# A change to a kernel

A Trainium2 kernel in raw Bass. Each change is traced through the code before it is run; then its result is given, and at the end why.

## The inputs

From the reference program:

~~~python
kernel_name = 'mk_conv_preact_d2_conv_nchw256_r2_909901'
_drawn_inputs = setup_inputs
def setup_inputs(seed: int=0):
    np.random.seed(seed)
    _w = jnp.asarray
    def _rec_inputs():
        import jax
        import jax.numpy as jnp
        _gk = jax.random.key(seed)
        x = -0.000125 + 0.9999 * jax.random.normal(jax.random.fold_in(_gk, 1), (2, 128, 128, 128), jnp.float32)
        return x
    x = _rec_inputs()
    def _L0_conv_setup():
        import jax, jax.numpy as jnp
        import numpy as np
        DIM = 128
        NUM_HEADS = 16
        WS = 8
        key = jax.random.key(seed)
        ks = jax.random.split(key, 6)
        B, C, H, W = (2, DIM, 128, 128)
        std = 1.0 / np.sqrt(C)
        x = jax.random.normal(ks[0], (B, C, H, W), dtype=jnp.float32)
        ac_w = jax.random.normal(ks[1], (C,), dtype=jnp.float32) * std
        ac_b = jax.random.normal(ks[2], (C,), dtype=jnp.float32) * 0.01
        qkv_w = jax.random.normal(ks[3], (3 * C, C), dtype=jnp.float32) * std
        proj_w = jax.random.normal(ks[4], (C, C), dtype=jnp.float32) * std
        proj_b = jax.random.normal(ks[5], (C,), dtype=jnp.float32) * 0.01
        return {'x': x, 'ac_w': ac_w, 'ac_b': ac_b, 'qkv_w': qkv_w, 'proj_w': proj_w, 'proj_b': proj_b}
    _L0_conv_all = _L0_conv_setup()
    _L0_conv_in = {k: v for k, v in _L0_conv_all.items() if k in ('ac_w', 'ac_b', 'qkv_w', 'proj_w', 'proj_b')}
    del _L0_conv_all
    def _L1_conv_setup():
        import jax, jax.numpy as jnp
        import numpy as np
        key = jax.random.key(seed)
        k1, k2, k3 = jax.random.split(key, 3)
        B, C, H, Wd = (16, 128, 56, 56)
        inp = jax.random.normal(k1, (B, C, H, Wd), dtype=jnp.float32)
        W = jax.random.normal(k2, (C, C, 3, 3), dtype=jnp.float32) / np.sqrt(C * 9)
        bias = jax.random.uniform(k3, (C, 1, 1), dtype=jnp.float32)
        return {'inp': inp, 'W': W, 'bias': bias}
    _L1_conv_all = _L1_conv_setup()
    _L1_conv_in = {k: v for k, v in _L1_conv_all.items() if k in ('W', 'bias')}
    del _L1_conv_all
    return {'x': x, 'L0_conv_ac_w': _L0_conv_in['ac_w'], 'L0_conv_ac_b': _L0_conv_in['ac_b'], 'L0_conv_qkv_w': _L0_conv_in['qkv_w'], 'L0_conv_proj_w': _L0_conv_in['proj_w'], 'L0_conv_proj_b': _L0_conv_in['proj_b'], 'L1_conv_W': _L1_conv_in['W'], 'L1_conv_bias': _L1_conv_in['bias']}
def setup_inputs(seed=0):
    import zlib
    import numpy as np
    out = dict(_drawn_inputs(seed))
    spreads = {}
    factors = {'L0_conv_ac_b': 40.345, 'L0_conv_proj_b': 5.661}
    for name, (base, spread) in spreads.items():
        noise = np.random.default_rng([zlib.crc32(name.encode()), seed]).standard_normal(out[name].shape)
        drawn = base * np.exp(spread * noise) if base else spread * noise
        out[name] = jnp.asarray(drawn.astype(out[name].dtype))
    for name, factor in factors.items():
        out[name] = (out[name] * factor).astype(out[name].dtype)
    return out
~~~

## The kernel

This version passes the check below. Parts that the changes do not touch are left out, as marked.

~~~python
from contextlib import ExitStack
import concourse.bass as bass
from concourse import mybir
F32 = mybir.dt.float32
F16 = mybir.dt.float16
ALU = mybir.AluOpType
ACT = mybir.ActivationFunctionType
AX = mybir.AxisListType
P = 128
BATCH = 2
C = 128
SIDE = 128
PIX = SIDE * SIDE
HEADS, HD, WS = 16, 8, 8
WIN = WS * WS
GROUPS, GC = 32, 4
EPS = 1e-5
UW = 8
UT = UW * WIN
UCOL = UW * WS
ACROSS = SIDE // UCOL
UNITS = PIX // UT
HG, HJ = 4, 4
PAIRS = UW // 2
PARTS = 3
ROWS = HJ * HD * PARTS
MROWS = 2 * HJ
HP = HEADS // 2
VC = 4 * HD
BUFS = 3
G_MAX = 6.0
PAIR_MAX = 4096.0
# ... lines 33 to 35 left out
CROWS = 8
CUNITS = SIDE // CROWS
HALO = CROWS + 2
WIDE = SIDE + 2
TAPS = 9
CHUNK = 4
AHEAD = 4
# ... lines 43 to 48 stand in the diff
            return ctx.enter_context(nc.sbuf_tensor(name, shape, dt))
        img = sb("img", [P, SIDE, SIDE])
        q_stack = sb("q_stack", [P, BUFS, HG, UT], F16)
        k_stack = sb("k_stack", [P, BUFS, HG, HJ, UT], F16)
        v_ext = sb("v_ext", [P, BUFS, UW, HP, VC])
# ... lines 54 to 60 left out
        ident = sb("ident", [P, P])
        share = sb("share", [P, P])
        ones = sb("ones", [2, P])
        vecs = sb("vecs", [P, 4])
        st = sb("st", [P, UNITS, 6])
        sc = sb("sc", [P, 24])
        cf = sb("cf", [P, 12])
# ... lines 68 to 76 stand in the diff
        probs = part(1024, 2 * 512).rearrange("p (s t) -> p s t", s=2)
# ... lines 78 to 88 stand in the diff
        c_out = [part(4096 + i * 1024, 1024).rearrange("p (r c) -> p r c", r=CROWS) for i in range(2)]
        raw_qkv = part(0, 384).rearrange("p (t c) -> p t c", t=3)
        raw_proj = part(384, 256).rearrange("p (a c r) -> p a c r", a=2, c=4)
        raw_conv = part(640, C * TAPS).rearrange("p (i k) -> p i k", k=TAPS)
        ps = ctx.enter_context(nc.psum_tensor("ps", [P, 8, 512], F32))
        S_B, ST_B, PV_B, GA, GB = 0, 2, 4, 6, 7
        m4 = sb("m4", [P, HJ])
        names = {}
        def sem(name, per=1):
            s = ctx.enter_context(nc.semaphore(name))
            names[name] = (s, per)
            return s
        aff_done = sem("aff_done"); gpre_done = sem("gpre_done"); g32_done = sem("g32_done")
        g_hi_done = sem("g_hi_done", 2); g_lo_done = sem("g_lo_done", 2)
        q_done = sem("q_done"); k_done = sem("k_done"); v_done = sem("v_done", 2)
# ... lines 104 to 150 stand in the diff
            with eng.Fori(0, (CUNITS - 4) // 2) as t:
                one(t * 2 + 1, 1, False, False)
                one(t * 2 + 2, 0, False, False)
            for t in range(CUNITS - 3, CUNITS):
                one(t, t % 2, False, t == CUNITS - 1)
        def key_major(row, by_window=False):
            if by_window:
                return row.rearrange("p (w k) -> p k w", w=UW)
            return row.rearrange("p (k w) -> p k w", w=UW)
        def peeled(i, k):
            return isinstance(i, int) and i == k
        def before_last(t):
            return 1 if peeled(t, CUNITS - 2) else 0
        def v_heads(bank, parity):
# ... lines 165 to 171 stand in the diff
            sp.dma_start(raw_qkv, qkv_w.rearrange("(t d) c -> d t c", t=3)).then_inc(w_in, 16)
            for a in range(2):
                sp.dma_start(raw_proj[:, a, :, 0:2 * HD], proj_w[:, a * 64:(a + 1) * 64].rearrange("o (c r) -> o c r", r=16)).then_inc(w_in, 16)
            sp.dma_start(raw_conv, conv_w.rearrange("o i h w -> o i (h w)")).then_inc(w_in, 16)
            for i, v in enumerate((ac_w, ac_b, proj_b)):
                sp.dma_start(vecs[:, i:i + 1], v.rearrange("(c a) -> c a", a=1)).then_inc(w_in, 16)
# ... lines 178 to 183 stand in the diff
                    if "B" in on:
                        d, mb = n + 2, (m + 2) % BUFS
                        after(sp, stack_in, d - 1)
                        for s in (q_lo_done, q_hi_done, k_hi_done, k_lo_done):
                            after(sp, s, d)
                        both = stackd[mb].rearrange("a r s t -> r a s t")
                        sp.dma_start(both[:, :, 0:2, :], qk[:, :, :].rearrange("p (a s) t -> p a s t", s=2)).then_inc(qk_sent, 16)
                        sp.dma_start(both[:, :, 2, :], qk[:, 1:3, :]).then_inc(qk_sent, 16)
                        after(sp, qk_sent, d)
# ... lines 193 to 198 stand in the diff
                            sp.dma_start(k_stack[n_r * j:n_r * j + n_r, mb, :, j, :], k_rows[j]).then_inc(stack_in, 16)
                    if "C" in on:
                        d, mb = n + 1, (m + 1) % BUFS
                        after(sp, m_in, d - 1)
                        after(sp, m_hi_done, d)
                        after(sp, m_lo_done, d)
                        sp.dma_start(maxd[mb], m_pair[:, :, :]).then_inc(m_sent, 16)
                        after(sp, m_sent, d)
                        after(sp, st_done, d - BUFS)
                        sp.dma_start(q_stack[ROWS:ROWS + MROWS, mb, :, :].rearrange("r g (p t) -> r (g p) t", p=PAIRS),
                                     maxd[mb].rearrange("(a j) s t -> (j s) a t", j=HJ)).then_inc(m_in, 16)
                iterations(sp, b, one)
                def conv_one(t, par, top, bottom):
                    n = t + b * CUNITS
                    row = t * CROWS
# ... lines 214 to 229 left out
        def _(pool):
# ... lines 231 to 243 left out
            g.affine_select(out=ident[:, :], in_=ident[:, :], compare_op=ALU.not_equal, fill=1.0,
                            base=0, pattern=[[-1, P]], channel_multiplier=1).then_inc(pool_set, 1)
            pool.wait_ge(pool_set, 7)
            sv = share[:, :].rearrange("p (a c) -> p a c", c=GC)
            g.affine_select(out=sv, in_=sv, compare_op=ALU.is_ge, fill=0.0,
                            base=0, pattern=[[-GC, GROUPS], [0, GC]], channel_multiplier=1).then_inc(pool_set, 1)
            pool.wait_ge(pool_set, 8)
            mv = m4[ROWS:P, :]
            g.affine_select(out=mv, in_=mv, compare_op=ALU.is_ge, fill=0.0,
                            base=0, pattern=[[-2, HJ]], channel_multiplier=1).then_inc(pool_set, 1)
            pool.wait_ge(pool_set, 9)
            g.affine_select(out=sv, in_=sv, compare_op=ALU.is_ge, fill=0.0,
                            base=GC - 1, pattern=[[GC, GROUPS], [0, GC]], channel_multiplier=-1).then_inc(pool_set, 1)
            pool.wait_ge(pool_set, 10)
            g.affine_select(out=mv, in_=mv, compare_op=ALU.is_ge, fill=0.0,
                            base=1, pattern=[[2, HJ]], channel_multiplier=-1).then_inc(pool_set, 1)
            pool.wait_ge(pool_set, 11)
            g.memset(k_stack[:, :, :, :, :].bitcast(F32), 0.0).then_inc(pool_set, 1)
# ... lines 262 to 287 stand in the diff
                    after(pool, cev_done, n)
                    g.tensor_tensor(c_out[par][:, :, :], c_out[par][:, :, :],
                                    img[:, bass.ds(t * CROWS, CROWS), :], ALU.add).then_inc(cadd_done, 1)
                conv_units(pool, b, conv_one)
        @block.scalar
        def _(act):
            a = nc.scalar
            for n in COUNTED:
                s, per = names[n]
                act.sem_inc(s, AHEAD * per)
# ... lines 298 to 300 left out
            act.wait_ge(pe_step, 3)
            a.copy(w_hi[:, :, :], ps[:, 0, 0:3 * P].rearrange("p (t d) -> p t d", t=3)).then_inc(act_step, 1)
            act.wait_ge(pe_step, 4)
            a.copy(pw[:, :, :], ps[:, 1, 0:2 * P].rearrange("p (t d) -> p t d", t=2)).then_inc(act_step, 1)
            for j in range(3):
                k0, k1 = 4 * j, min(4 * j + 4, TAPS)
                act.wait_ge(pe_step, 5 + j)
# ... lines 308 to 313 stand in the diff
                        after(act, st_done, n, w + 1)
# ... lines 315 to 347 stand in the diff
                            act.wait_ge(coef_ready, 2 * b + 1)
# ... lines 349 to 369 stand in the diff
                    n = t + b * CUNITS
                    def high(t, n, par, r0, r1):
                        after(act, conv_done, n - 2)
                        a.activation(cx_hi[par][:, r0:r1, 1:1 + SIDE], img[:, bass.ds(t * CROWS - 1 + r0, r1 - r0), :],
                                     ACT.Identity, scale=cf[:, C_SLOPE:C_SLOPE + 1], bias=cf[:, C_OFF:C_OFF + 1]).then_inc(chi_done, 1)
                    if top:
                        act.wait_ge(coef_ready, 2 * b + 2)
# ... lines 377 to 379 left out
                    for c in range(2):
                        after(act, conv_done, n, c + 1)
                        after(act, out_done, n - 2)
                        a.activation(c_out[par][:, CHUNK * c:CHUNK * c + CHUNK, :],
                                     ps[:, 2 * par + c, :].rearrange("p (r c) -> p r c", r=CHUNK), ACT.Identity,
                                     scale=ws[:, R_CONV:R_CONV + 1], bias=vecs[:, 3:4]).then_inc(cev_done, 1)
                conv_units(act, b, conv_one)
        @block.vector
        def _(dve):
            v = nc.vector
            chain = [0]
            def link(ins):
                chain[0] += 1
                ins.then_inc(dve_step, 1)
                dve.wait_ge(dve_step, chain[0])
            dve.wait_ge(w_in, 16 * 8)
            v.tensor_reduce(am[:, 0:1], raw_qkv, AX.XY, ALU.max, apply_absolute_value=True).then_inc(amax_done, 1)
            v.tensor_reduce(am[:, 1:2], raw_conv, AX.XY, ALU.max, apply_absolute_value=True).then_inc(amax_done, 1)
            dve.wait_ge(pe_step, 1)
            link(v.tensor_reduce(am[0:2, 2:3], ps[0:2, 0, 0:P], AX.X, ALU.max))
            dve.wait_ge(pool_set, 7)
            v.tensor_scalar(am[0:2, 4:6], ident[0:2, 0:2], am[0:2, 2:3], None, ALU.mult).then_inc(diag_done, 1)
            dve.wait_ge(pe_step, 2)
            link(v.tensor_scalar(am[:, 6:8], ps[:, 0, 0:2], TINY, None, ALU.max))
            link(v.reciprocal(ws[:, 6:8], am[:, 6:8]))
            for col, src, f in ((S_QKV, ws[:, 6:7], QKV_SCALE), (S_CONV, ws[:, 7:8], CONV_SCALE),
                                (R_QKV, am[:, 6:7], 1.0 / QKV_SCALE), (R_CONV, am[:, 7:8], 1.0 / CONV_SCALE)):
# ... lines 407 to 412 stand in the diff
            for i in range(UNITS):
                dve.wait_ge(x_in[i // 8], 16)
                last = v.bn_stats(st[:, i, :], flat[:, i * UT:(i + 1) * UT])
            link(last)
            def norm(k):
# ... lines 418 to 420 left out
                v.bn_aggr(sc[:, 0:2], st[:, :, :].rearrange("p u s -> p (u s)")).then_inc(aggr_done, 1)
# ... lines 422 to 425 left out
                v.tensor_tensor(dev, t1, var, ALU.add).then_inc(dev_done, 1)
                dve.wait_ge(gvar_done, k + 1)
                v.tensor_scalar(gv, ps[:, GA, 1:2], EPS, None, ALU.add).then_inc(var_done, 1)
# ... lines 429 to 436 left out
            for c in range(3):
                if c == 0:
                    dve.wait_ge(act_step, 1)
                    link(v.tensor_tensor(w_lo[:, :, :], ps[:, 0, 0:3 * P].rearrange("p (t d) -> p t d", t=3), w_hi[:, :, :], ALU.subtract))
                k0, k1 = 4 * c, min(4 * c + 4, TAPS)
# ... lines 442 to 448 stand in the diff
            for b in range(BATCH):
                gm, r, t0, t1 = norm(2 * b)
                link(v.tensor_tensor(t0, r, vecs[:, 0:1], ALU.mult))
                link(v.tensor_tensor(t1, t0, gm, ALU.mult))
                link(v.tensor_tensor(sc[:, 9:10], vecs[:, 1:2], t1, ALU.subtract))
                link(v.tensor_tensor(cf[:, A_SLOPE:A_SLOPE + 1], t0, r, ALU.mult))
                link(v.tensor_tensor(cf[:, A_OFF:A_OFF + 1], sc[:, 9:10], r, ALU.mult))
                v.tensor_copy(cf[:, A_MEAN:A_MEAN + 1], gm).then_inc(coef_ready, 1)
# ... lines 457 to 474 stand in the diff
                            if p == 0 and h == 0:
                                after(dve, mt_done, n)
                            v.tensor_reduce(m_all[:, 0, 2 * h:2 * h + 2, p, :],
                                            ps[:, S_B + h, :].rearrange("p (g j k) -> p g j k", g=2, k=WIN), AX.X,
                                            ALU.max).then_inc(max_done, 1)
# ... lines 480 to 500 stand in the diff
                        after(dve, g32_done, n + 2)
                        v.scalar_tensor_tensor(out=gpre.rearrange("p (r c) -> p r c", r=WS),
                                               in0=img[:, bass.ds(row, WS), bass.ds(col, UCOL)],
# ... lines 504 to 524 stand in the diff
                gm, r, t0, t1 = norm(2 * b + 1)
                link(v.tensor_copy(cf[:, C_SLOPE:C_SLOPE + 1], r))
                link(v.tensor_tensor(t0, gm, r, ALU.mult))
                v.tensor_scalar(cf[:, C_OFF:C_OFF + 1], t0, -1.0, None, ALU.mult).then_inc(coef_ready, 1)
                dve.wait_ge(coef_ready, 2 * b + 2)
                for buf in cx_hi + cx_lo:
                    v.memset(buf[:, :, 0:WIDE:WIDE - 1], 0.0).then_inc(pads_zero, 1)
                for buf in (cx_hi[0], cx_lo[0]):
                    v.memset(buf[:, 0, 1:1 + SIDE], 0.0).then_inc(pads_zero, 1)
                def conv_one(t, par, top, bottom):
                    n = t + b * CUNITS
                    def low(t, n, par, r0, r1):
                        rows = cx32[:, r0:r1, :]
                        after(dve, clo_done, n - 1)
                        v.tensor_scalar(rows, img[:, bass.ds(t * CROWS - 1 + r0, r1 - r0), :],
                                        cf[:, C_SLOPE:C_SLOPE + 1], cf[:, C_OFF:C_OFF + 1], ALU.mult, ALU.add).then_inc(cx_done, 1)
# ... lines 541 to 566 left out
        def _(pe):
            t_ = nc.tensor
# ... lines 569 to 594 left out
            for b in range(BATCH):
                norm(2 * b)
                def one(i, m, on):
                    n = i + b * UNITS
                    def project(which, bank, event):
                        mb = (m + 2) % BUFS
                        three(ps[:, bank, :], w_hi[:, which, :], w_lo[:, which, :],
                              g_hi[:, mb, :, 0, :], g_lo[:, mb, :, 0, :]).then_inc(event, 1)
                    def v_rows(h):
                        mb = (m + 2) % BUFS
                        bank = GA + h
                        if h == 0:
                            after(pe, q_lo_done, n + 2)
                        else:
                            after(pe, k_lo_done, n + 2)
                        for w in range(4 * h, 4 * h + 4):
                            twice = [g[:, mb, w, :, :].rearrange("p e q -> p (e q)") for g in (g_hi, g_lo)]
# ... lines 612 to 619 stand in the diff
                            after(pe, max_done, n + 1, 2 * p + h - 1)
                            for gg in range(2):
                                for w in range(2):
# ... lines 623 to 630 stand in the diff
                        after(pe, exp_done, n, w - 1)
# ... lines 632 to 639 stand in the diff
                        if w % 4 == 0:
                            after(pe, o_done, n - 1, w // 4 + 1)
                        for hp in range(HP):
                            a, c = hp // 4, hp % 4
                            col = (w % 4) * P + a * WIN
                            mm = t_.matmul(ps[32 * c:32 * c + 32, PV_B + w // 4, col:col + WIN],
                                           v_ext[:, m, w, hp, :], probs[:, w % 2, hp * WIN:(hp + 1) * WIN],
                                           start=True, stop=True)
                        mm.then_inc(pv_done, 1)
                    def output(d):
                        after(pe, o_done, d)
                        for a in range(2):
                            mm = t_.matmul(ps[:, GB, :], pw[:, a, :], o_n[:, :, a, :], start=(a == 0), stop=(a == 1))
                        mm.then_inc(proj_done, 1)
                    if "B" in on:
                        after(pe, g_hi_done, n + 2)
                        after(pe, g_lo_done, n + 2)
                        after(pe, m_lo_done, n)
# ... lines 658 to 690 stand in the diff
                    n = t + b * CUNITS
                    after(pe, chi_done, n)
                    after(pe, clo_done, n)
                    if top:
                        pe.wait_ge(pads_zero, 8 * b + 6)
                    if bottom:
                        pe.wait_ge(pads_zero, 8 * b + 8)
                    for c in range(2):
                        after(pe, cev_done, n - 2, c + 1)
                        for k in range(TAPS):
                            rows = slice(CHUNK * c + k // 3, CHUNK * c + k // 3 + CHUNK)
                            cols = slice(k % 3, k % 3 + SIDE)
                            mm = three(ps[:, 2 * par + c, :], c_hi[:, k, :], c_lo[:, k, :],
                                       cx_hi[par][:, rows, cols], cx_lo[par][:, rows, cols],
                                       first=(k == 0), last=(k == TAPS - 1))
# ... lines 706 to 726 left out
~~~

## The check

Each version is built for the chip and then run in the instruction-level simulator with its race detector on. The run must end, and the outputs must be finite and agree with the reference within bounds. A version can fail by a data race, a semaphore race, a deadlock, NaN or inf, wrong values, a read of memory that it has not written, or a refusal by the build. The simulator fills memory that was never written with NaN and refuses most reads of bytes that still belong to an earlier tile. The race detector takes semaphore waits and drains, with what follows from them, as order. Queue order serves between TensorE's matmuls and transposes, except in the row-tile case below; on another engine it does not order a compute instruction's write after an earlier compute instruction's read, whatever the distance. It also counts as data races, when nothing orders them, two engines on one PSUM bank and 32-partition quadrant, reads included; two matmuls from different row tiles of one tiling mode into one bank and quadrant; and two Pool instructions in which different Q7 cores both read or both write the same 16 partitions, the cores being counted from each operand's start partition. A wait on an engine's compute instruction covers its earlier compute instructions. Most reads of SBUF or PSUM bytes last written under another tensor's name are refused, padding included.

## Change 1, to the kernel above

~~~diff
--- before.py
+++ after.py
@@ -43,6 +43,7 @@
 def build(nc, x, ac_w, ac_b, qkv_w, proj_w, proj_b, conv_w, conv_b, out):
     stackd = nc.dram_tensor("stack_scratch", [BUFS, 2, P, PARTS, UT], F16, kind="Internal").ap()
     maxd = nc.dram_tensor("max_scratch", [BUFS, PAIRS * HEADS, 2, P], F16, kind="Internal").ap()
+    zerod = nc.dram_tensor("zero_scratch", [MROWS, HG, UT], F16, kind="Internal").ap()
     ctx = ExitStack()
     with ctx:
         def sb(name, shape, dt=F32):
@@ -68,9 +69,8 @@
         am = sb("am", [P, 8])
         ws = sb("ws", [P, 8])
         m_all = sb("m_all", [P, 2, HG, PAIRS, HJ])
-        tick = sb("tick", [P, 1])
         m_pair = sb("m_pair", [PAIRS * HEADS, 2, P], F16)
-        work = sb("work", [P, 6912])
+        work = sb("work", [P, 6656])
         def part(at, n):
             return work[:, at:at + n]
         qk = part(0, 1024).bitcast(F16).rearrange("p (s t) -> p s t", s=4)
@@ -78,11 +78,11 @@
         aff = part(2048, 512)
         gpre = part(2560, 512)
         g32 = part(3072, 512)
-        rden = part(3584, 512)
-        rsh = part(4096, 512)
+        sums = part(3584, 512)
+        guess = part(4096, 512)
+        recip = part(6144, 512)
         o_n = part(4608, 1024).rearrange("p (w a q) -> p w a q", w=UW, a=2)
         res = part(5632, 512)
-        n16 = HALO * WIDE
         cx_hi = [part(i * 652, 650).bitcast(F16).rearrange("p (r c) -> p r c", r=HALO) for i in range(2)]
         cx_lo = [part(1304 + i * 652, 650).bitcast(F16).rearrange("p (r c) -> p r c", r=HALO) for i in range(2)]
         cx32 = part(2608, HALO * SIDE).rearrange("p (r c) -> p r c", r=HALO)
@@ -104,47 +104,50 @@
         q_hi_done = sem("q_hi_done"); q_lo_done = sem("q_lo_done")
         k_hi_done = sem("k_hi_done"); k_lo_done = sem("k_lo_done")
         v_even_done = sem("v_even_done", 2); v_odd_done = sem("v_odd_done", 2)
-        qk_sent = sem("qk_sent", 32); stack_in = sem("stack_in", 80)
+        qk_sent = sem("qk_sent", 32); stack_in = sem("stack_in", 96)
         s_done = sem("s_done", 8); max_done = sem("max_done", 8)
         mt_done = sem("mt_done"); m_hi_done = sem("m_hi_done"); m_lo_done = sem("m_lo_done")
         m_sent = sem("m_sent", 16); m_in = sem("m_in", 16)
         st_done = sem("st_done", 8); exp_done = sem("exp_done", 8); pv_done = sem("pv_done", 8)
-        rden_done = sem("rden_done", 2); rsh_done = sem("rsh_done", 2); o_done = sem("o_done", 2)
+        sums_done = sem("sums_done", 2); ln_done = sem("ln_done", 2); guess_done = sem("guess_done", 2)
+        newton_done = sem("newton_done", 2); recip_done = sem("recip_done", 2); o_done = sem("o_done", 2)
         proj_done = sem("proj_done"); res_done = sem("res_done"); x1_done = sem("x1_done")
         bn_done = sem("bn_done")
         chi_done = sem("chi_done"); cx_done = sem("cx_done"); clo_done = sem("clo_done")
         conv_done = sem("conv_done", 2); cev_done = sem("cev_done", 2); cadd_done = sem("cadd_done")
         out_done = sem("out_done", 16); next_in = sem("next_in", 16); nbn_done = sem("nbn_done")
         settled = sem("settled")
-        w_in = sem("w_in"); x_in = [sem(f"x_in{i}") for i in range(4)]
+        zeros_out = sem("zeros_out"); w_in = sem("w_in"); x_in = [sem(f"x_in{i}") for i in range(4)]
         pool_set = sem("pool_set"); pe_step = sem("pe_step"); act_step = sem("act_step")
         dve_step = sem("dve_step"); coef_ready = sem("coef_ready"); pads_zero = sem("pads_zero")
         aggr_done = sem("aggr_done"); gmean_done = sem("gmean_done"); dev_done = sem("dev_done")
         gvar_done = sem("gvar_done"); var_done = sem("var_done"); root_done = sem("root_done")
         amax_done = sem("amax_done"); diag_done = sem("diag_done"); scaled_done = sem("scaled_done")
         COUNTED = [n for n in names if n not in (
-            "settled w_in x_in0 x_in1 x_in2 x_in3 pool_set pe_step act_step dve_step coef_ready pads_zero "
+            "settled zeros_out w_in x_in0 x_in1 x_in2 x_in3 pool_set pe_step act_step dve_step coef_ready pads_zero "
             "amax_done diag_done scaled_done aggr_done gmean_done dev_done gvar_done var_done root_done".split())]
         def after(eng, s, unit, k=None):
             name = next(n for n, (h, _) in names.items() if h is s)
             per = names[name][1]
             eng.wait_ge(s, unit * per + (AHEAD * per + (per if k is None else k)))
             if eng is nc.sync:
-                eng.sem_inc(settled, 1)
+                settle(eng)
+        def settle(eng):
+            eng.sem_inc(settled, 1)
         def pixels(u):
             return (u // ACROSS) * WS, (u % ACROSS) * UCOL
         block = ctx.enter_context(nc.Block())
         def iterations(eng, b, one):
             def active(i):
-                return {s for s, lead in (("G", 3), ("B", 2), ("C", 1), ("D", 0), ("R", -1))
+                return {s for s, lead in (("G", 3), ("B", 2), ("C", 1), ("D", 0), ("R", -1), ("X", -2))
                         if 0 <= i + lead < UNITS}
-            first, turns = 1, (UNITS - 4) // BUFS
+            first, turns = 2, (UNITS - 5) // BUFS
             for i in range(-3, first):
                 one(i, i % BUFS, active(i))
             with eng.Fori(0, turns) as t:
                 for k in range(BUFS):
                     one(t * BUFS + (first + k), (first + k) % BUFS, active(first))
-            for i in range(first + turns * BUFS, UNITS + 1):
+            for i in range(first + turns * BUFS, UNITS + 2):
                 one(i, i % BUFS, active(i))
         def conv_units(eng, b, one):
             one(0, 0, True, False)
@@ -165,7 +168,7 @@
             rows = slice(64 * parity, 64 * parity + 64)
             return ps[rows, bank, :].rearrange("p (w h e d) -> p w h e d", w=4, e=2, d=HD)[:, :, :, parity, :]
         A_SLOPE, A_OFF, A_MEAN, C_SLOPE, C_OFF = 0, 1, 2, 3, 4
-        S_QKV, S_CONV, R_QKV, R_CONV, R_EXP = 0, 1, 2, 3, 4
+        S_QKV, S_CONV, R_QKV, R_CONV, R_EXP, R_RES = 0, 1, 2, 3, 4, 5
         @block.sync
         def _(sp):
             sp.wait_ge(pool_set, 1)
@@ -178,6 +181,9 @@
             sp.dma_start(vecs[:, 3:4], conv_b.rearrange("c a b -> c (a b)")).then_inc(w_in, 16)
             for i in range(4):
                 sp.dma_start(img[:, 32 * i:32 * i + 32, :], x[0, :, 32 * i:32 * i + 32, :]).then_inc(x_in[i], 16)
+            sp.wait_ge(pool_set, 12)
+            sp.dma_start(zerod, k_stack[0:MROWS, 0, :, 0, :]).then_inc(zeros_out, 16)
+            sp.wait_ge(zeros_out, 16)
             for b in range(BATCH):
                 def one(i, m, on):
                     n = i + b * UNITS
@@ -193,6 +199,7 @@
                         after(sp, st_done, d - BUFS)
                         sp.dma_start(q_stack[0:ROWS, mb, :, :],
                                      stackd[mb, 0].rearrange("(g r) s t -> (r s) g t", g=HG)).then_inc(stack_in, 16)
+                        sp.dma_start(q_stack[ROWS:ROWS + MROWS, mb, :, :], zerod).then_inc(stack_in, 16)
                         k_rows = stackd[mb, 1].rearrange("(g j d) s t -> j (d s) g t", g=HG, j=HJ)
                         for j in range(HJ):
                             n_r = HD * PARTS
@@ -262,26 +269,39 @@
             pool.wait_ge(pool_set, 12)
             g.memset(v_ext[:, :, :, :, :], 0.0).then_inc(pool_set, 1)
             pool.wait_ge(pool_set, 13)
+            g.memset(q_stack[ROWS:P, :, :, :], 0.0).then_inc(pool_set, 1)
+            pool.wait_ge(pool_set, 14)
             ve = v_ext[:, :, :, :, :].rearrange("p m w h v -> p (m w h) v")
             g.memset(ve[0:64, :, 2 * HD:3 * HD], 1.0).then_inc(pool_set, 1)
-            pool.wait_ge(pool_set, 14)
+            pool.wait_ge(pool_set, 15)
             g.memset(ve[64:P, :, 3 * HD:4 * HD], 1.0).then_inc(pool_set, 1)
-            pool.wait_ge(pool_set, 15)
+            pool.wait_ge(pool_set, 16)
             for b in range(BATCH):
                 def one(i, m, on):
                     n = i + b * UNITS
+                    def newton(d, h):
+                        after(pool, guess_done, d, h + 1)
+                        after(pool, o_done, d, h)
+                        g.tensor_tensor(recip, sums, guess, ALU.mult).then_inc(newton_done, 1)
+                        after(pool, newton_done, d, h + 1)
+                        settle(pool)
+                        g.scalar_tensor_tensor(out=recip, in0=recip, scalar=-2.0, in1=guess,
+                                               op0=ALU.add, op1=ALU.mult).then_inc(recip_done, 1)
+                    if "X" in on:
+                        row, col = pixels(i - 2)
+                        here = img[:, bass.ds(row, WS), bass.ds(col, UCOL)]
+                        after(pool, res_done, n - 2)
+                        g.tensor_tensor(here, here, res.rearrange("p (r c) -> p r c", r=WS), ALU.add).then_inc(x1_done, 1)
                     if "R" in on:
-                        d = n - 1
-                        row, col = pixels(i - 1)
-                        here = img[:, bass.ds(row, WS), bass.ds(col, UCOL)]
-                        after(pool, res_done, d)
-                        g.tensor_tensor(here, here, res.rearrange("p (r c) -> p r c", r=WS), ALU.add).then_inc(x1_done, 1)
+                        newton(n - 1, 1)
                     if "G" in on:
                         d, mb = n + 3, m % BUFS
                         after(pool, g_hi_done, d)
                         for e in range(2):
                             g.tensor_tensor(g_lo[:, mb, :, e, :], g32.rearrange("p (w q) -> p w q", w=UW),
                                             g_hi[:, mb, :, e, :], ALU.subtract).then_inc(g_lo_done, 1)
+                    if "D" in on:
+                        newton(n, 0)
                 iterations(pool, b, one)
                 def conv_one(t, par, top, bottom):
                     n = t + b * CUNITS
@@ -308,6 +328,7 @@
                 a.copy(c_hi[:, k0:k1, :], ps[:, 2 + j, 0:(k1 - k0) * P].rearrange("p (t d) -> p t d", t=k1 - k0)).then_inc(act_step, 1)
             for b in range(BATCH):
                 root(2 * b)
+                act.preload_act_table_set("natural_log_exp_and_others")
                 def one(i, m, on):
                     n = i + b * UNITS
                     def exps(w):
@@ -315,33 +336,17 @@
                         after(act, pv_done, n, w - 1)
                         a.activation(probs[:, w % 2, :], ps[:, ST_B + w % 2, :], ACT.Exp,
                                      scale=ws[:, R_EXP:R_EXP + 1]).then_inc(exp_done, 1)
-                    if "B" in on:
-                        after(act, q_done, n + 2)
-                        after(act, qk_sent, n + 1)
-                        a.copy(qk[:, 1, :], ps[:, GA, :]).then_inc(q_hi_done, 1)
-                        after(act, k_done, n + 2)
-                        a.copy(key_major(qk[:, 2, :]), key_major(ps[:, GB, :], True)).then_inc(k_hi_done, 1)
-                    if "D" in on:
-                        exps(0)
-                    for h in range(2):
-                        if "B" in on:
-                            mb = (m + 2) % BUFS
-                            after(act, v_done, n + 2, h + 1)
-                            after(act, pv_done, n + 2 - BUFS)
-                            a.copy(v_ext[0:64, mb, 4 * h:4 * h + 4, :, 0:HD],
-                                   v_heads(GA + h, 0)).then_inc(v_even_done, 1)
-                        if "D" in on:
-                            exps(1 + h)
-                    if "D" in on:
-                        exps(3)
-                    if "R" in on:
-                        after(act, proj_done, n - 1)
-                        after(act, x1_done, n - 2)
-                        a.activation(res.rearrange("p (y n x) -> p n y x", y=WS, n=UW),
-                                     ps[:, GB, :].rearrange("p (n y x) -> p n y x", y=WS, n=UW), ACT.Identity,
-                                     scale=ws[:, R_QKV:R_QKV + 1], bias=vecs[:, 2:3]).then_inc(res_done, 1)
-                    if "D" in on:
-                        exps(4)
+                    def guesses(d, h):
+                        after(act, sums_done, d, h + 1)
+                        a.activation(guess, sums, ACT.Ln).then_inc(ln_done, 1)
+                        after(act, ln_done, d, h + 1)
+                        a.activation(guess, guess, ACT.Exp, scale=-1.0).then_inc(guess_done, 1)
+                    def v_even(h):
+                        mb = (m + 2) % BUFS
+                        after(act, v_done, n + 2, h + 1)
+                        after(act, pv_done, n + 2 - BUFS)
+                        a.copy(v_ext[0:64, mb, 4 * h:4 * h + 4, :, 0:HD],
+                               v_heads(GA + h, 0)).then_inc(v_even_done, 1)
                     if "G" in on:
                         row, col = pixels(i + 3)
                         if peeled(i, -3):
@@ -349,21 +354,47 @@
                         after(act, gpre_done, n + 2)
                         a.activation(aff.rearrange("p (r c) -> p r c", r=WS), img[:, bass.ds(row, WS), bass.ds(col, UCOL)],
                                      ACT.Identity, scale=cf[:, A_SLOPE:A_SLOPE + 1], bias=cf[:, A_OFF:A_OFF + 1]).then_inc(aff_done, 1)
-                    if "D" in on:
-                        exps(5)
-                    if "C" in on:
-                        after(act, mt_done, n + 1)
-                        after(act, m_sent, n)
-                        a.mul(m_pair[:, 0, :], ps[0:PAIRS * HEADS, GA, 0:P], 1.0 / PAIR_MAX).then_inc(m_hi_done, 1)
-                    if "D" in on:
-                        exps(6)
+                    if "B" in on:
+                        after(act, q_done, n + 2)
+                        after(act, qk_sent, n + 1)
+                        a.copy(qk[:, 1, :], ps[:, GA, :]).then_inc(q_hi_done, 1)
+                        after(act, k_done, n + 2)
+                        a.copy(key_major(qk[:, 2, :]), key_major(ps[:, GB, :], True)).then_inc(k_hi_done, 1)
+                    if "R" in on:
+                        guesses(n - 1, 1)
+                    if "D" in on:
+                        exps(0)
+                    if "B" in on:
+                        v_even(0)
+                    if "D" in on:
+                        exps(1)
                     if "G" in on:
                         after(act, g32_done, n + 3)
                         after(act, v_done, n)
                         for e in range(2):
                             a.copy(g_hi[:, m % BUFS, :, e, :], g32.rearrange("p (w q) -> p w q", w=UW)).then_inc(g_hi_done, 1)
                     if "D" in on:
+                        exps(2)
+                    if "B" in on:
+                        v_even(1)
+                    if "D" in on:
+                        for w in (3, 4, 5):
+                            exps(w)
+                    if "C" in on:
+                        after(act, mt_done, n + 1)
+                        after(act, m_sent, n)
+                        a.mul(m_pair[:, 0, :], ps[0:PAIRS * HEADS, GA, 0:P], 1.0 / PAIR_MAX).then_inc(m_hi_done, 1)
+                    if "D" in on:
+                        exps(6)
+                    if "R" in on:
+                        after(act, proj_done, n - 1)
+                        after(act, x1_done, n - 2)
+                        a.activation(res.rearrange("p (y n x) -> p n y x", y=WS, n=UW),
+                                     ps[:, GB, :].rearrange("p (n y x) -> p n y x", y=WS, n=UW), ACT.Identity,
+                                     scale=ws[:, R_RES:R_RES + 1], bias=vecs[:, 2:3]).then_inc(res_done, 1)
+                    if "D" in on:
                         exps(7)
+                        guesses(n, 0)
                 iterations(act, b, one)
                 root(2 * b + 1)
                 def conv_one(t, par, top, bottom):
@@ -407,6 +438,7 @@
                 link(v.tensor_scalar(ws[:, col:col + 1], src, f, None, ALU.mult))
             link(v.tensor_scalar(ws[:, 5:6], ws[:, R_QKV:R_QKV + 1], HD ** -0.5, None, ALU.mult))
             link(v.tensor_tensor(ws[:, R_EXP:R_EXP + 1], ws[:, 5:6], ws[:, R_QKV:R_QKV + 1], ALU.mult))
+            link(v.tensor_scalar(ws[:, R_RES:R_RES + 1], ws[:, R_QKV:R_QKV + 1], -1.0, None, ALU.mult))
             v.tensor_scalar(raw_qkv, raw_qkv, ws[:, S_QKV:S_QKV + 1], None, ALU.mult).then_inc(scaled_done, 1)
             v.tensor_scalar(raw_conv, raw_conv, ws[:, S_CONV:S_CONV + 1], None, ALU.mult).then_inc(scaled_done, 1)
             flat = img[:, :, :].rearrange("p r c -> p (r c)")
@@ -442,7 +474,7 @@
                 dve.wait_ge(act_step, 3 + c)
                 link(v.tensor_tensor(c_lo[:, k0:k1, :], ps[:, 2 + c, 0:(k1 - k0) * P].rearrange("p (t d) -> p t d", t=k1 - k0),
                                      c_hi[:, k0:k1, :], ALU.subtract))
-            dve.wait_ge(pool_set, 15)
+            dve.wait_ge(pool_set, 16)
             for j in range(HJ):
                 rows = k_stack[ROWS:ROWS + MROWS, :, :, j, :].rearrange("p m g t -> p (m g) t")
                 link(v.tensor_scalar(rows, rows, m4[ROWS:ROWS + MROWS, j:j + 1], None, ALU.add))
@@ -457,18 +489,21 @@
                 dve.wait_ge(coef_ready, 2 * b + 1)
                 def one(i, m, on):
                     n = i + b * UNITS
+                    def sum_rows(d, h):
+                        after(dve, pv_done, d, 4 * h + 4)
+                        after(dve, recip_done, d, h)
+                        v.stream_shuffle(sums, ps[:, PV_B + h, :], [16 + j % 16 for j in range(32)]).then_inc(sums_done, 1)
                     def divide(d, h):
-                        after(dve, pv_done, d, 4 * h + 4)
-                        after(dve, o_done, d, h)
-                        v.reciprocal(rden, ps[:, PV_B + h, :]).then_inc(rden_done, 1)
-                        after(dve, rden_done, d, h + 1)
-                        v.memset(tick[:, :], 0.0)
-                        v.stream_shuffle(rsh, rden, [16 + j % 16 for j in range(32)]).then_inc(rsh_done, 1)
-                        after(dve, rsh_done, d, h + 1)
+                        after(dve, recip_done, d, h + 1)
                         after(dve, proj_done, d - 1)
                         v.tensor_tensor(o_n[:, 4 * h:4 * h + 4, :, :],
                                         ps[:, PV_B + h, :].rearrange("p (w a q) -> p w a q", w=4, a=2),
-                                        rsh.rearrange("p (w a q) -> p w a q", w=4, a=2), ALU.mult).then_inc(o_done, 1)
+                                        recip.rearrange("p (w a q) -> p w a q", w=4, a=2), ALU.mult).then_inc(o_done, 1)
+                    def v_odd(h):
+                        after(dve, v_done, n + 2, h + 1)
+                        after(dve, pv_done, n + 2 - BUFS)
+                        v.tensor_copy(v_ext[64:P, (m + 2) % BUFS, 4 * h:4 * h + 4, :, HD:2 * HD],
+                                      v_heads(GA + h, 1)).then_inc(v_odd_done, 1)
                     def row_max(p):
                         for h in range(2):
                             after(dve, s_done, n + 1, 2 * p + h + 1)
@@ -480,21 +515,8 @@
                     if peeled(i, 0) and b:
                         after(dve, out_done, b * CUNITS - 1)
                     if "R" in on:
-                        divide(n - 1, 1)
-                    if "B" in on:
-                        after(dve, q_hi_done, n + 2)
-                        v.tensor_tensor(qk[:, 0, :], ps[:, GA, :], qk[:, 1, :], ALU.subtract).then_inc(q_lo_done, 1)
-                        after(dve, k_hi_done, n + 2)
-                        v.tensor_tensor(key_major(qk[:, 3, :]), key_major(ps[:, GB, :], True), key_major(qk[:, 2, :]),
-                                        ALU.subtract).then_inc(k_lo_done, 1)
-                    for p in range(PAIRS):
-                        if "C" in on:
-                            row_max(p)
-                        if "B" in on and p < 2:
-                            after(dve, v_done, n + 2, p + 1)
-                            after(dve, pv_done, n + 2 - BUFS)
-                            v.tensor_copy(v_ext[64:P, (m + 2) % BUFS, 4 * p:4 * p + 4, :, HD:2 * HD],
-                                          v_heads(GA + p, 1)).then_inc(v_odd_done, 1)
+                        divide(n - 1, 0)
+                        sum_rows(n - 1, 1)
                     if "G" in on:
                         row, col = pixels(i + 3)
                         after(dve, aff_done, n + 3)
@@ -504,21 +526,42 @@
                                                scalar=cf[:, A_MEAN:A_MEAN + 1],
                                                in1=aff.rearrange("p (r c) -> p r c", r=WS),
                                                op0=ALU.subtract, op1=ALU.mult).then_inc(gpre_done, 1)
+                    if "B" in on:
+                        after(dve, q_hi_done, n + 2)
+                        v.tensor_tensor(qk[:, 0, :], ps[:, GA, :], qk[:, 1, :], ALU.subtract).then_inc(q_lo_done, 1)
+                        after(dve, k_hi_done, n + 2)
+                        v.tensor_tensor(key_major(qk[:, 3, :]), key_major(ps[:, GB, :], True), key_major(qk[:, 2, :]),
+                                        ALU.subtract).then_inc(k_lo_done, 1)
+                    if "G" in on:
                         after(dve, gpre_done, n + 3)
                         after(dve, g_lo_done, n + 2)
                         v.tensor_scalar(g32.rearrange("p (n y x) -> p y n x", n=UW, y=WS),
                                         gpre.rearrange("p (y n x) -> p y n x", y=WS, n=UW),
                                         0.0, G_MAX, ALU.max, ALU.min).then_inc(g32_done, 1)
-                    if "D" in on:
-                        divide(n, 0)
+                    if "C" in on:
+                        row_max(0)
+                    if "B" in on:
+                        v_odd(0)
+                    if "C" in on:
+                        row_max(1)
+                    if "R" in on:
+                        divide(n - 1, 1)
+                    if "C" in on:
+                        row_max(2)
+                    if "B" in on:
+                        v_odd(1)
+                    if "C" in on:
+                        row_max(3)
+                    if "D" in on:
+                        sum_rows(n, 0)
                     if "C" in on:
                         after(dve, m_hi_done, n + 1)
                         v.scalar_tensor_tensor(out=m_pair[:, 1, :], in0=ps[0:PAIRS * HEADS, GA, 0:P], scalar=1.0 / PAIR_MAX,
                                                in1=m_pair[:, 0, :], op0=ALU.mult, op1=ALU.subtract).then_inc(m_lo_done, 1)
-                    if "R" in on:
-                        row, col = pixels(i - 1)
-                        after(dve, x1_done, n - 1)
-                        v.bn_stats(st[:, bass.ds(i - 1, 1), :].rearrange("p a s -> p (a s)"),
+                    if "X" in on:
+                        row, col = pixels(i - 2)
+                        after(dve, x1_done, n - 2)
+                        v.bn_stats(st[:, bass.ds(i - 2, 1), :].rearrange("p a s -> p (a s)"),
                                    img[:, bass.ds(row, WS), bass.ds(col, UCOL)]).then_inc(bn_done, 1)
                 iterations(dve, b, one)
                 after(dve, bn_done, (b + 1) * UNITS - 1)
@@ -612,8 +655,8 @@
                             o = ps[:, bank, (w % 4) * P:(w % 4 + 1) * P]
                             mm = three(o, twice[0], twice[1], w_hi[:, 2, :], w_lo[:, 2, :])
                         mm.then_inc(v_done, 1)
-                    def keys(buf, rows, g, j0, j1, w):
-                        return k_stack[rows, buf, g, j0:j1, :].rearrange("p j (k n) -> p (j k) n", n=UW)[:, :, w]
+                    def keys(buf, g, j0, j1, w):
+                        return k_stack[:, buf, g, j0:j1, :].rearrange("p j (k n) -> p (j k) n", n=UW)[:, :, w]
                     def scores(p):
                         mb = (m + 1) % BUFS
                         for h in range(2):
@@ -623,8 +666,8 @@
                                     win = 2 * p + w
                                     tok = slice(win * WIN, (win + 1) * WIN)
                                     mm = t_.matmul(ps[64 * w:64 * w + 64, S_B + h, gg * 256:gg * 256 + 256],
-                                                   q_stack[0:ROWS, mb, 2 * h + gg, tok],
-                                                   keys(mb, slice(0, ROWS), 2 * h + gg, 0, HJ, win), start=True, stop=True)
+                                                   q_stack[:, mb, 2 * h + gg, tok],
+                                                   keys(mb, 2 * h + gg, 0, HJ, win), start=True, stop=True)
                             mm.then_inc(s_done, 1)
                     def scores_t(w):
                         tok = slice(w * WIN, (w + 1) * WIN)
@@ -632,8 +675,8 @@
                         for hp in range(HP):
                             g, j = hp // 2, 2 * (hp % 2)
                             mm = t_.matmul(ps[:, ST_B + w % 2, hp * WIN:(hp + 1) * WIN],
-                                           keys(m, slice(0, ROWS + MROWS), g, j, j + 2, w),
-                                           q_stack[0:ROWS + MROWS, m, g, tok], start=True, stop=True)
+                                           keys(m, g, j, j + 2, w),
+                                           q_stack[:, m, g, tok], start=True, stop=True)
                         mm.then_inc(st_done, 1)
                     def weigh(w):
                         after(pe, exp_done, n, w + 1)
@@ -658,33 +701,50 @@
                         project(0, GA, q_done)
                         after(pe, res_done, n - 2)
                         project(1, GB, k_done)
-                    for w in range(UW):
-                        if "C" in on and w < PAIRS:
-                            if w == 0:
-                                after(pe, stack_in, n + 1)
-                            scores(w)
-                        if "D" in on:
-                            if w == 0:
-                                after(pe, m_in, n)
+                    if "C" in on:
+                        after(pe, stack_in, n + 1)
+                        scores(0)
+                    if "D" in on:
+                        after(pe, m_in, n)
+                        scores_t(0)
+                    if "C" in on:
+                        scores(1)
+                    if "D" in on:
+                        scores_t(1)
+                    if "B" in on:
+                        v_rows(0)
+                    if "D" in on:
+                        weigh(0)
+                    if "C" in on:
+                        scores(2)
+                    if "D" in on:
+                        scores_t(2)
+                        weigh(1)
+                    if "B" in on:
+                        v_rows(1)
+                    if "C" in on:
+                        scores(3)
+                    if "D" in on:
+                        for w in (3, 4, 5):
                             scores_t(w)
-                            if w > 0:
-                                weigh(w - 1)
-                        if "B" in on and w < 2:
-                            v_rows(w)
-                        if "R" in on and w == 2:
-                            if "B" in on:
-                                after(pe, v_even_done, n + 2)
-                                after(pe, v_odd_done, n + 2)
-                            output(n - 1)
-                        if "C" in on and w == 4:
-                            after(pe, max_done, n + 1)
-                            if "B" in on:
-                                after(pe, v_even_done, n + 2, 1)
-                                after(pe, v_odd_done, n + 2, 1)
-                            t_.transpose(ps[:, GA, 0:P], m_all[:, :, :, :, :].rearrange("p e g a j -> p (e g a j)"),
-                                         ident[:, :]).then_inc(mt_done, 1)
-                    if "D" in on:
-                        weigh(UW - 1)
+                            weigh(w - 1)
+                    if "R" in on:
+                        if "B" in on:
+                            after(pe, v_even_done, n + 2)
+                            after(pe, v_odd_done, n + 2)
+                        output(n - 1)
+                    if "C" in on:
+                        after(pe, max_done, n + 1)
+                        if "B" in on:
+                            after(pe, v_even_done, n + 2, 1)
+                            after(pe, v_odd_done, n + 2, 1)
+                        t_.transpose(ps[:, GA, 0:P], m_all[:, :, :, :, :].rearrange("p e g a j -> p (e g a j)"),
+                                     ident[:, :]).then_inc(mt_done, 1)
+                    if "D" in on:
+                        for w in (6, 7):
+                            scores_t(w)
+                            weigh(w - 1)
+                        weigh(7)
                 iterations(pe, b, one)
                 norm(2 * b + 1)
                 def conv_one(t, par, top, bottom):
~~~

### Trace

1. Hunks in order.
- `zerod`: DRAM scratch [8, 4, 512] F16.
- `tick` removed. `work` becomes 6656 columns. `sums` takes 3584..4096, `guess` 4096..4608, `recip` 6144..6656. `n16` dropped.
- Semaphores: `stack_in` 80 to 96. `sums_done`, `ln_done`, `guess_done`, `newton_done`, `recip_done` replace two; `zeros_out` added. New `settle`; new stage X at -2, loop from 2.
- SP: `zerod` filled once, then copied to `q_stack[96:104]` each unit.
- Pool: memset of `q_stack[96:128]`, `pool_set` to 16, `newton`, x1 add moved to X.
- Act: table preload, `guesses`, reordered stages, `R_RES`.
- DVE: `R_RES`, `sum_rows`, new `divide`, reordered stages.
- PE: scores and transposed scores over 128 rows, reordered stages.

2. Layout. `recip` ends at 6144+512 = 6656, the new width. `c_out` ends at 4096+2048 = 6144, so `recip` overlaps nothing. SBUF shrinks. Printed semaphores total about 67. Printed lines no longer use `n16` or `tick`; lines left out cannot be checked.

3. Loop bounds. UNITS = 32. Peeled -3..1, then turns = 27//3 = 9 cover 2..28, then 29..33. At i=2 X handles unit 0; at 28 G handles 31; at 33 X handles 31. `active(2)` has all six stages, true through 28. Slot `(2+k)%3` equals i%3. `first + turns*BUFS` = 29 joins without a gap.

4. Zero rows: could `zerod` be copied from bytes not yet zero? Pool's k_stack memset waits for 11 and raises 12; SP has `sp.wait_ge(pool_set, 12)`. SP then waits 16 on `zeros_out`, so neither the copies nor later DMA writes of `k_stack[0:8]` race. DVE's mask add touches rows 96..103 only. Six DMAs of 16 per unit (two q, four k) give 96, matching `stack_in`.

5. Is `q_stack` defined on all 128 rows? Pool zeroes 96..127 of all three slots before `pool_set` reaches 14. DVE waits for 16 before the loops; SP's stack DMAs wait for `q_lo_done` from DVE, and PE for `stack_in`. Rows 104..127 stay zero. k rows 96..103 hold the mask and 104..127 are zero. With q rows 96..103 zero, the extra score terms vanish.

6. Could the max rows be in place when scores(d) reads, or zeros when scores_t(d) reads? The max DMA waits `m_lo_done` d, which follows m_hi, the transpose, and `after(pe, max_done, n + 1)`, hence all eight score groups. The zero DMA for d waits `st_done` d-3, the last reader of that slot, which itself waited `m_in`. Both write pairs are ordered. scores_t(n) waits `m_in` n.

7. Arithmetic. The first Newton op gives s·g, the second (s·g − 2)·g, about −1/s. `o_n` and the projection are negative, and `ws[:, R_RES]` = −R_QKV restores the sign, bias added afterwards. Column 5 was the temporary for R_EXP, overwritten after that link. Ln then Exp(−x) approximates 1/s; exp's error is up to hundreds of ULP, and one Newton step squares the relative error. The Trainium skill's ScalarE page puts exp and ln together in `natural_log_exp_and_others`, with cheap functions in every set.

8. Shuffle. Ones sit in v columns 16..23 for keys 0..63 and 24..31 for 64..127, so PV rows 16..31 of each quadrant are sums. Mask `16 + j % 16` puts them under rows 0..15. The source is now PSUM; the VectorE page of the Trainium skill lists a PSUM rate for `STREAM_SHUFFLE`, so that operand is usable.

9. New buffers, half h. `sums`: DVE waits `recip_done` (d,h), all earlier halves, so Pool's reads have ended. Act's Ln read precedes `guess_done`, hence `recip_done`. `guess`: Ln waits `sums_done`, so transitively on Pool's old read; the in-place Exp waits `ln_done`. `recip`: Newton waits `o_done` (d,h), and the second op waits `newton_done`. With d=0, h=0 that value is 8, the preload. `divide` waits `recip_done` (d,h+1). Each write after a read is closed by a wait, not queue order.

10. `settle(pool)` adds a second engine to `settled`. No printed line waits on it, so no wait can be met by the wrong increment.

11. Deadlock, middle iteration n. `divide(n-1,0)` needs Newton from the end of Pool's n-1, Act's last guess there, and sum_rows(n-1,0), all earlier. `sum_rows(n-1,1)` needs weigh(7) of n-1. q_hi, k_hi, then `guesses(n-1,1)` follow on Act. Pool's X needs res(n-2), from Act's iteration n-1, so Newton proceeds. PE weigh(0) needs o_done half 1, at DVE's start. v_rows(0) needs q_lo, before row_max(0). scores(1) needs row_max(0), which precedes v_odd(0). weigh(4) needs `divide(n-1,1)`, after row_max(1), whose scores(1) is earlier on PE.

12. Act's m_hi waits for the transpose; exps(5) precedes it, and PE's scores_t(5) precedes output and transpose. exps(6) needs weigh(4), also earlier. res needs output(n-1), earlier on PE, and x1 of n-2, at Pool's start. No cycle. At i=32, divide, sum, guess, Newton, divide, output, res finish unit 31; X adds it at 33.

13. PSUM. sum_rows(n,0) reads bank 4 while PE writes bank 5; weigh(0) later waits for `divide`. Output into GB waits both v copies with B on. At i=31 and 32 B is off: could output overwrite GB while res(n-2) reads? Output waits `o_done`, Newton and `guesses(n-1,1)`, issued on Act after res(n-2), so a wait covers it. At i=30, transpose into GA waits `max_done`, after DVE's old m_lo, which waited m_hi. Even and odd v copies use different partition halves. Score matmuls now use all four row groups, so no row-tile pair appears.

14. Batch change. `guess`, `o_n` and `res` overlap `c_out`. At b=1, i=0 DVE waits `out_done` before sum_rows, and Act's guess waits `sums_done`. Into conv, DVE waits the last `bn_done`, which follows x1, res, projection, Newton and the guesses.

15. Legality. Pool's tensor inputs in the loops are SBUF, start at partition 0, and core shares match there. The Trainium skill does not say whether `scalar_tensor_tensor` runs on GpSimd, nor anything about `preload_act_table_set`; these are the remaining build risks, with no printed line against them.

16. Weighing. No race, cycle, unwritten read or sign error follows from the printed lines. The riskiest new access is the zero DMA into `q_stack[96:104]`, closed by `after(sp, st_done, d - BUFS)` and the `m_lo_done` chain. The forecast is a pass, with a build refusal next.

Verdict before the run: it passes the check (chance of passing: 79 in 100).

### Result

The version was refused by the build.

~~~text
ValueError: I-1049: Engine Pool is invalid for TensorScalarPtr instruction. Must be DVE. A scalar_tensor_tensor runs only on the Vector engine (DVE), and the compiler refuses the program. Use nc.vector.scalar_tensor_tensor
  line 305, in _: iterations(pool, b, one)
  line 146, in iterations: one(i, i % BUFS, active(i))
  line 304, in one: newton(n, 0)
  line 288, in newton: g.scalar_tensor_tensor(out=recip, in0=recip, scalar=-2.0, in1=guess,
~~~

## Trying a fix

Step 15 named this risk. I-1049 refuses Pool for TensorScalarPtr at line 288, the `g.scalar_tensor_tensor` in `newton`, reached through line 304, `newton(n, 0)`. The second Newton operation must run on DVE; `divide` is its only consumer, and DVE then raises `recip_done`. The other printed Pool arithmetic is `tensor_tensor`.

~~~diff
--- before.py
+++ after.py
@@ -284,8 +284,4 @@
                         after(pool, o_done, d, h)
                         g.tensor_tensor(recip, sums, guess, ALU.mult).then_inc(newton_done, 1)
-                        after(pool, newton_done, d, h + 1)
-                        settle(pool)
-                        g.scalar_tensor_tensor(out=recip, in0=recip, scalar=-2.0, in1=guess,
-                                               op0=ALU.add, op1=ALU.mult).then_inc(recip_done, 1)
                     if "X" in on:
                         row, col = pixels(i - 2)
@@ -495,4 +491,7 @@
                         v.stream_shuffle(sums, ps[:, PV_B + h, :], [16 + j % 16 for j in range(32)]).then_inc(sums_done, 1)
                     def divide(d, h):
+                        after(dve, newton_done, d, h + 1)
+                        v.scalar_tensor_tensor(out=recip, in0=recip, scalar=-2.0, in1=guess,
+                                               op0=ALU.add, op1=ALU.mult).then_inc(recip_done, 1)
                         after(dve, recip_done, d, h + 1)
                         after(dve, proj_done, d - 1)
~~~

DVE waits for Pool's product, writes `recip`, and waits for `recip_done` before reading it. Act overwrites `guess` only after a later `sums_done`, so DVE's read has ended; Pool overwrites `recip` only after `o_done`. Apart from `settled`, on which no printed line waits, semaphore counts and buffers stay unchanged, and no new cycle appears. The refusal came before the Act block was traced, so `preload_act_table_set` may still be refused, as may the PSUM shuffle later. These hidden faults are the main risk; a pass remains more likely. Chance of passing: 77 in 100.

The patched version failed with a data race.

~~~text
PsumBankConflict: PSUM bank conflict (core 0): PE WRITE(ps) and the earlier DVE READ(ps) both use PSUM bank 6, partitions 64-95, and nothing orders them: the earlier instruction is DVE instruction #80 and engine PE is only synchronized with DVE instructions through #79. Two engines may not access one 2048-byte PSUM bank within the same 32-partition quadrant at the same time, reads included and whether or not their bytes overlap (here partitions 64-127 on DVE and 0-127 on PE): the bank is one single-ported RAM per partition and the hardware does not arbitrate. On trn2 the NEFF runs to completion and NRT reports TRAINIUM_NC_ERROR_TYPE_PSUM_COLLISION (NRT_EXEC_COMPLETED_WITH_ERR, code 1004), a colliding read can return corrupted data and a colliding Activation or DVE write is mostly dropped; measured for every pairing of a PE write, an Activation read or write and a DVE read or write in one block, clean across quadrants and across banks. Order the two with a semaphore wait, or put them on different banks. (neuron-cc's scheduler fences such pairs, in a pass concourse does not run; Tile s
~~~

### A second try, on top of the first

The build now accepts the program: the first fault is gone, and a race it hid shows. The message is cut at its end. Bank 6 is `GA`; the DVE read of partitions 64-127 fits `v_odd(0)`, likely #80 at i=-2, directly after the `g32` write, #79. At i=-1 PE runs `project(0, GA, q_done)` for unit 1, waiting for `g_lo_done` of unit 1, which follows #79, and `m_lo_done` of unit -1, preloaded. Change 1 moved the `g32` write before `v_odd`. At i=-2 no transpose or output waits for the copies either. `project(1, GB, k_done)` has the same gap for `v_odd(1)` and `v_even(1)`. From i=0 `m_lo_done` n covers both. PE needs both copies of unit n+1 before projecting; one pair of waits there mends both banks.

~~~diff
--- before.py
+++ after.py
@@ -698,4 +698,6 @@
                         after(pe, g_lo_done, n + 2)
                         after(pe, m_lo_done, n)
+                        after(pe, v_even_done, n + 1)
+                        after(pe, v_odd_done, n + 1)
                         project(0, GA, q_done)
                         after(pe, res_done, n - 2)
~~~

At i=-1 both waits ask for unit 0, whose four copies need only the `v_rows` of i=-2, so nothing waits in a circle. At i=-2 they ask for the preload or the last unit of the previous batch. From i=0 the copies precede `m_lo_done` n already. No buffer or increment changes. Bank reuse at i=30 to 33 and the batch change show no further gap in the printed lines, though left-out lines or numerical bounds may still fail it. Chance of passing: 81 in 100.

The patched version passed the check.

The run confirms that the DVE step is accepted and that the race is gone; not run on a chip. The patch cures both faults, giving up Newton's second operation on Pool. From i=0 its PE waits are redundant. The `GB` half was not tested alone. The match to #80 rests on left-out lines. The four copies do not need "only" `v_rows`: they also wait for `pv_done` of `n + 2 - BUFS`, met by then.

## Why change 1 failed

`scalar_tensor_tensor` belongs to DVE alone; this rule comes from the build's message. Before the change the printed lines issued it only as `v.scalar_tensor_tensor`, for `gpre` and `m_pair`. Shapes, addresses and waits play no part in the refusal.

The second rule is in the check and on the Trainium skill's PSUM page: two engines may not use one bank and quadrant at once, reads included. Before the change `g32` was written after both `v_odd` copies, and the `g_hi` copies came after both `v_even` copies, so the waits of `project` on `g_lo_done` and `g_hi_done` covered all four reads. After the change both `v_odd` copies follow `g32`, and the second `v_even` copy follows `g_hi`; of the four, those waits still cover only the first `v_even` copy. The gap is open where the projections of i=-1 follow the copies of i=-2.

On a chip. The build refuses this version, so no program exists and nothing reaches a chip.

The trace in hindsight. Step 15 reached the instruction but left it as a remaining risk "with no printed line against them". The printed code gave a warning: the kernel before the change has this operation on DVE only, while its printed Pool instructions are `memset`, `affine_select` and `tensor_tensor`. A new engine for an existing operation deserved more weight than a chance of 79.

Step 13 is incomplete. It follows the waits of the output and the transpose, but not the trips in which both are off and B is on. There the next `project` overwrites `GA` and `GB` with only the `g_hi` and `g_lo` waits to protect the v copies, and the change had reordered those. The second run showed the race on `GA`; the one on `GB` follows from the same lines and was not reported separately. Step 16 is therefore wrong where it says that no race follows from the printed lines.

To carry over. When a change moves an operation to an engine where the kernel has not used it, check that this engine accepts the instruction before tracing its waits. When it reorders stages, check in the first trips, where some stages are off and counts are preloaded, which wait still covers each PSUM read.
